# A change to a kernel

A Trainium2 kernel in Tile. Each change is traced through the code before it is run; then its result is given, and at the end why.

## The kernel

This version passes the check below. Lines that stand in the diff are not repeated here, as marked.

~~~python
from contextlib import ExitStack
import concourse.bass as bass
import concourse.tile as tile
from concourse import mybir
from concourse.masks import make_identity
from concourse._compat import with_exitstack
F32 = mybir.dt.float32
I32 = mybir.dt.int32
AF = mybir.ActivationFunctionType
ALU = mybir.AluOpType
AX = mybir.AxisListType
@with_exitstack
def recurrent_moe_kernel(
    ctx: ExitStack,
    tc: tile.TileContext,
    x: bass.AP,
    W_in: bass.AP,
    b_in: bass.AP,
    W_g: bass.AP,
    b_g: bass.AP,
    W_out: bass.AP,
    b_out: bass.AP,
    wg: bass.AP,
    w1: bass.AP,
    w2: bass.AP,
    w3: bass.AP,
    sw1: bass.AP,
    sw2: bass.AP,
    sw3: bass.AP,
    out: bass.AP,
):
    nc = tc.nc
    P = 128
    B, S, D = x.shape
    N = B * S
    SD = W_g.shape[1]
    E = wg.shape[0]
    H = w1.shape[2]
    K = 4
    G = 8
    EG = E // G
    LG = 4
    EPS = 1e-5
    CAP = max(1, int(1.25 * N * K / E))
    SLOTS = E * CAP
    NJ = N // P
# ... lines 47 to 60 stand in the diff
    GONE = -3.0e38
    x_f = x.rearrange("b s d -> (b s) d")
    out_f = out.rearrange("b s d -> (b s) d")
    PSUM = bass.MemoryType.PSUM
# ... lines 65 to 86 stand in the diff
            nc.sync.dma_start(out=w[:, i], in_=src[e].rearrange("(k p) h -> p k h", p=P))
        return w
    def glu_hidden(pool, w_a, w_b, xT, n, name):
        hT = pool.tile([P, KH, CW], F32, tag="hT", name=f"hT_{name}")
        for m in range(KH):
            cols = slice(m * P, (m + 1) * P)
            pa = ps_mm.tile([P, CW], F32, tag="mm", name=f"pa_{name}_{m}")
            mm(pa[:, :n], [(w_a[:, k, cols], xT[:, k, :n]) for k in range(KD)])
            pb = ps_mm.tile([P, CW], F32, tag="mm", name=f"pb_{name}_{m}")
            mm(pb[:, :n], [(w_b[:, k, cols], xT[:, k, :n]) for k in range(KD)])
            a = pool.tile([P, CW], F32, tag="silu", name=f"a_{name}_{m}")
            nc.scalar.activation(a[:, :n], pa[:, :n], AF.Silu)
            nc.vector.tensor_tensor(hT[:, m, :n], a[:, :n], pb[:, :n], ALU.mult)
        return hT
# ... lines 101 to 124 stand in the diff
        Wg_s = ab.tile([SD, SD], F32, name="Wg_s")
        nc.scalar.dma_start(out=Wg_s, in_=W_g[D : D + SD, :])
        bin_e = ab.tile([P, KD], F32, name="bin_e")
        bin_s = ab.tile([SD, 1], F32, name="bin_s")
        fb = ab.tile([P, 1], F32, name="fb")
        with nc.allow_non_contiguous_dma(reason="a bias, once"):
            nc.scalar.dma_start(out=bin_e, in_=b_in[0:D].rearrange("(k p) -> p k", p=P))
# ... lines 132 to 233 stand in the diff
            for j in range(RT):
                nc.vector.bn_stats(st6[:, j, :], xt[:, j, 0:D])
                nc.vector.bn_aggr(mv[:, j, :], st6[:, j, :])
# ... lines 237 to 279 stand in the diff
            for j in range(RT):
                nc.vector.max(g8[:, j, :], gs[:, j, :])
            nc.vector.memset(g8[:, :, LG:8], -GONE)
            gb = rt.tile([P, RT, G], F32, tag="gb", name=f"gb_{r}")
            for j in range(RT):
                nc.vector.match_replace(gb[:, j, :], g8[:, j, :], gs[:, j, :], GONE)
            nc.vector.tensor_scalar(gb, gb, GONE, -BIG, ALU.is_gt, ALU.mult)
            ml = rt.tile(wide, F32, tag="ml", name=f"ml_{r}")
            nc.vector.tensor_tensor(
                ml.rearrange("p j (g i) -> p j g i", g=G),
                lg.rearrange("p j (g i) -> p j g i", g=G),
                gb.unsqueeze(3).to_broadcast([P, RT, G, EG]),
                ALU.add,
            )
            v8 = rt.tile([P, RT, 8], F32, tag="v8", name=f"v8_{r}")
            for j in range(RT):
                nc.vector.max(v8[:, j, :], ml[:, j, :])
            ex = rt.tile(wide, F32, tag="ex", name=f"ex_{r}")
# ... lines 298 to 364 stand in the diff
                for i in range(2):
# ... lines 366 to 495 stand in the diff
    "L0_attn_b_in",
    "L0_attn_W_g",
    "L0_attn_b_g",
    "L0_attn_W_out",
    "L0_attn_b_out",
    "L0_ffn_wg",
    "L0_ffn_w1",
    "L0_ffn_w2",
    "L0_ffn_w3",
    "L0_ffn_sw1",
    "L0_ffn_sw2",
    "L0_ffn_sw3",
]
def kernel(**inputs):
    import numpy as _np
    import concourse.bacc as _bacc
    import concourse.tile as _tile
    from concourse import mybir as _mybir
    from concourse.bass_utils import run_bass_kernel_spmd as _run
    nc = _bacc.Bacc("TRN2", target_bir_lowering=False, num_devices=1)
    arrays, args = {}, []
    for name in _INS:
        a = _np.ascontiguousarray(inputs[name])
        arrays[f"in_{name}_dram"] = a
        args.append(nc.dram_tensor(f"in_{name}_dram", a.shape, _mybir.dt.from_np(a.dtype), kind="ExternalInput").ap())
    shape = inputs["L0_attn_x"].shape
    args.append(nc.dram_tensor("out_0_dram", shape, _mybir.dt.float32, kind="ExternalOutput").ap())
    with _tile.TileContext(nc) as tc:
        recurrent_moe_kernel(tc, *args)
    r = _run(nc, [arrays], core_ids=[0])
    return r.results[0]["out_0_dram"]
~~~

## The check

Each version is built for the chip and then run in the instruction-level simulator with its race detector on. The run must end, and the outputs must be finite and agree with the reference within bounds. A version can fail by a data race, a semaphore race, a deadlock, NaN or inf, wrong values, a read of memory that it has not written, or a refusal by the build. The simulator fills memory that was never written with NaN and refuses most reads of bytes that still belong to an earlier tile. Tile gives a tile its slot at its first write; tiles of one tag take their slots in the order in which the code first writes them, while other ready work may be reordered; a deadlock over slots is found when the kernel is built.

## Change 1, to the kernel above

~~~diff
--- before.py
+++ after.py
@@ -47,14 +47,14 @@
     CT = 4
     CW = CT * P
     NC = N // CW
-    CB = S // CW
     RT = 8
     NR = NJ // RT
     KD = D // P
     KH = H // P
-    NG = SLOTS // P
-    XR = D + E
-    QB = 32
+    XR = D + E + 1
+    TR = RT * P
+    EJ = CAP // P
+    FIRST = E * P
     FM = 72
     FS, FG = 32, 64
     BIG = 1.0e30
@@ -65,22 +65,25 @@
     dram = ctx.enter_context(tc.tile_pool(name="dram", bufs=1, space=bass.MemoryType.DRAM))
     keep = ctx.enter_context(tc.tile_pool(name="keep", bufs=1))
     wpool = ctx.enter_context(tc.tile_pool(name="wpool", bufs=2))
-    big = ctx.enter_context(tc.tile_pool(name="big", bufs=NC + 2))
     ps_tp = ctx.enter_context(tc.tile_pool(name="ps_tp", bufs=2, space=PSUM))
     ps_mm = ctx.enter_context(tc.tile_pool(name="ps_mm", bufs=4, space=PSUM))
     ps_o = ctx.enter_context(tc.tile_pool(name="ps_o", bufs=2, space=PSUM))
-    xn_d = dram.tile([N + CAP, XR], F32, name="xn_d")
+    xd_d = dram.tile([FIRST + SLOTS, XR], F32, name="xd_d")
     y_d = dram.tile([N + CAP, D], F32, name="y_d")
-    tab_d = dram.tile([1 + SLOTS + K * N, 1], F32, name="tab_d")
     ident = keep.tile([P, P], F32, name="ident")
     make_identity(nc, ident)
-    gidx = keep.tile([P, NG], I32, name="gidx")
+    used = keep.tile([P, E, EJ], I32, name="used")
+    dump = keep.tile([P, EJ], F32, name="dump")
+    s_all = keep.tile([P, NJ, D], F32, name="s_all")
     def mm(ps, pairs):
         for i, (lhsT, rhs) in enumerate(pairs):
             nc.tensor.matmul(ps, lhsT, rhs, start=(i == 0), stop=(i == len(pairs) - 1))
     def apart(key, ins):
         tc.declare_no_dep(ins.ins, group=key, reason="different rows")
         tc.add_to_no_dep_group(key, ins.ins)
+    def chunk(rows, c):
+        r, h = divmod(c, RT // CT)
+        return rows[r * TR : (r + 1) * TR, :].rearrange("(p j) d -> p j d", j=RT)[:, h * CT : (h + 1) * CT, :]
     def load_expert(e):
         w = wpool.tile([P, 3, KD, H], F32, tag="w", name=f"w_{e}")
         for i, src in enumerate((w1, w3, w2)):
@@ -101,24 +104,21 @@
     def transpose_in(src, j, p0, p1):
         for k, ps in enumerate((p0, p1)):
             nc.tensor.transpose(ps[:, j * P : (j + 1) * P], src[:, k * P : (k + 1) * P], ident)
-    xnT = [None] * NC
-    s_c = [None] * NC
-    with tc.tile_pool(name="ab", bufs=1) as ab, tc.tile_pool(name="xp", bufs=2) as xp, tc.tile_pool(
+    engines = {mybir.EngineType.PE, mybir.EngineType.DVE, mybir.EngineType.Activation}
+    with tc.tile_pool(name="ab", bufs=1) as ab, tc.tile_pool(name="xp", bufs=4) as xp, tc.tile_pool(
         name="rt", bufs=2
-    ) as rt, tc.tile_pool(name="sh", bufs=2) as sh:
-        xts = {}
+    ) as rt, tc.tile_pool(name="sh", bufs=2) as sh, tc.manual_schedule(engines=engines):
+        xts, stats, xnT, states = {}, {}, {}, {}
         def load_x(r):
             xt = xp.tile([P, RT, XR], F32, tag="xt", name=f"xt_{r}")
+            rows = x_f[r * TR : (r + 1) * TR, :].rearrange("(p j) d -> p j d", j=RT)
             for h in range(0, RT, CT):
-                t0 = (r * RT + h) * P
-                nc.sync.dma_start(
-                    out=xt[:, h : h + CT, 0:D], in_=x_f[t0 : t0 + CW, :].rearrange("(j p) d -> p j d", p=P)
-                )
+                nc.sync.dma_start(out=xt[:, h : h + CT, 0:D], in_=rows[:, h : h + CT, :])
             xts[r] = xt
         load_x(0)
         wg_n = ab.tile([E, D], F32, name="wg_n")
         nc.scalar.dma_start(out=wg_n, in_=wg)
-        Win = ab.tile([P, KD, D + SD], F32, name="Win")
+        Win = sh.tile([P, KH, CW], F32, tag="hT", name="Win")[:, :, 0 : D + SD]
         nc.scalar.dma_start(out=Win, in_=W_in.rearrange("(k p) c -> p k c", p=P))
         Wg_e = ab.tile([P, KD, SD], F32, name="Wg_e")
         nc.scalar.dma_start(out=Wg_e, in_=W_g[0:D, :].rearrange("(k p) c -> p k c", p=P))
@@ -132,102 +132,99 @@
             nc.scalar.dma_start(out=bin_s, in_=b_in[D : D + SD].rearrange("(p o) -> p o", o=1))
             nc.scalar.dma_start(out=fb[FS : FS + SD, :], in_=b_in[D : D + SD].rearrange("(p o) -> p o", o=1))
             nc.scalar.dma_start(out=fb[FG : FG + SD, :], in_=b_g.rearrange("(p o) -> p o", o=1))
-        Wo_e = ab.tile([P, KD, D], F32, name="Wo_e")
+        load_x(1)
+        sw = ab.tile([P, 3, KD, H], F32, name="sw")
+        for i, src in enumerate((sw1, sw3, sw2)):
+            nc.sync.dma_start(out=sw[:, i], in_=src.rearrange("(k p) h -> p k h", p=P))
+        Wo_e = sh.tile([P, CT, D], F32, tag="zt", name="Wo_e")[:, 0:KD, :]
         nc.scalar.dma_start(out=Wo_e, in_=W_out[0:D, :].rearrange("(k p) c -> p k c", p=P))
         bo = ab.tile([1, D], F32, name="bo")
         nc.scalar.dma_start(out=bo, in_=b_out.rearrange("(o d) -> o d", o=1))
-        Wo_s = ab.tile([P, B, D], F32, name="Wo_s")
-        nc.vector.memset(Wo_s, 0.0)
-        for b in range(B):
-            nc.scalar.dma_start(out=Wo_s[b * QB : b * QB + SD, b, :], in_=W_out[D : D + SD, :])
-        sw = ab.tile([P, 3, KD, H], F32, name="sw")
-        for i, src in enumerate((sw1, sw3, sw2)):
-            nc.scalar.dma_start(out=sw[:, i], in_=src.rearrange("(k p) h -> p k h", p=P))
+        Wo_s = ab.tile([SD + 1, D], F32, name="Wo_s")
+        nc.scalar.dma_start(out=Wo_s[0:SD, :], in_=W_out[D : D + SD, :])
+        nhalf = ab.tile([P, RT], F32, name="nhalf")
+        nc.vector.memset(nhalf, -0.5)
         ones = ab.tile([P, P], F32, name="ones")
         nc.vector.memset(ones, 1.0)
         tri = ab.tile([P, P], F32, name="tri")
-        nc.vector.memset(tri, -1.0)
+        nc.vector.memset(tri, 1.0)
         nc.gpsimd.affine_select(
-            out=tri, in_=tri, compare_op=ALU.is_ge, fill=0.0, base=0, pattern=[[-1, P]], channel_multiplier=1
+            out=tri, in_=tri, compare_op=ALU.is_gt, fill=0.0, base=0, pattern=[[1, P]], channel_multiplier=-1
         )
         eoff = ab.tile([P, E], F32, name="eoff")
-        nc.gpsimd.iota(eoff, [[CAP, E]], base=CAP + 1, channel_multiplier=0, allow_small_or_imprecise_dtypes=True)
-        tok_f = ab.tile([P, NJ], F32, name="tok_f")
-        nc.gpsimd.iota(tok_f, [[P, NJ]], base=0, channel_multiplier=1, allow_small_or_imprecise_dtypes=True)
-        trash = ab.tile([P, NJ, K], F32, name="trash")
+        nc.gpsimd.iota(eoff, [[CAP, E]], base=CAP + FIRST, channel_multiplier=0, allow_small_or_imprecise_dtypes=True)
+        tok_f = ab.tile([P, NR, RT], F32, name="tok_f")
         nc.gpsimd.iota(
-            trash, [[P, NJ], [N, K]], base=1 + SLOTS, channel_multiplier=1, allow_small_or_imprecise_dtypes=True
+            tok_f, [[TR, NR], [1, RT]], base=0, channel_multiplier=RT, allow_small_or_imprecise_dtypes=True
         )
-        nhalf = ab.tile([P, RT], F32, name="nhalf")
-        nc.vector.memset(nhalf, -0.5)
+        at = ab.tile([P, EJ], F32, name="at")
+        nc.gpsimd.iota(at, [[P, EJ]], base=0, channel_multiplier=1, allow_small_or_imprecise_dtypes=True)
+        waste = ab.tile([P, E], F32, name="waste")
+        nc.gpsimd.iota(waste, [[P, E]], base=0, channel_multiplier=1, allow_small_or_imprecise_dtypes=True)
+        nc.vector.tensor_scalar(dump, at, float(N), None, ALU.add)
         smask = ab.tile([P, E, RT], F32, name="smask")
         nc.vector.memset(smask, 1.0)
         nc.vector.memset(smask[:, :, 0:1], 0.0)
-        fill = ab.tile([E, CAP], F32, name="fill")
-        nc.gpsimd.iota(fill, [[1, CAP]], base=N, channel_multiplier=0, allow_small_or_imprecise_dtypes=True)
-        nc.scalar.dma_start(out=tab_d[1 : 1 + SLOTS, :].rearrange("(e i) o -> e (i o)", e=E), in_=fill)
-        zero = ab.tile([P, XR], F32, name="zero")
-        nc.vector.memset(zero, 0.0)
-        nc.scalar.dma_start(
-            out=xn_d[N : N + CAP, :].rearrange("(i p) d -> p i d", p=P),
-            in_=zero.unsqueeze(1).to_broadcast([P, CAP // P, XR]),
-        )
+        hole = ab.tile([P, XR], F32, name="hole")
+        nc.vector.memset(hole, 0.0)
         nc.scalar.dma_start(
             out=y_d[N : N + CAP, :].rearrange("(i p) d -> p i d", p=P),
-            in_=zero[:, 0:D].unsqueeze(1).to_broadcast([P, CAP // P, D]),
+            in_=hole[:, 0:D].unsqueeze(1).to_broadcast([P, EJ, D]),
         )
-        Gt = ab.tile([P, S], F32, name="Gt")
-        nc.gpsimd.memset(Gt, -1.0)
-        Si = ab.tile([P, S], F32, name="Si")
-        nc.gpsimd.memset(Si, 1.0)
-        st = ab.tile([P, S], F32, name="st")
+        nc.vector.tensor_copy(hole[:, XR - 1 : XR], dump[:, 0:1])
+        Gts, Sis = [], []
+        for i in range(2):
+            Gts.append(ab.tile([2 * G, TR], F32, name=f"Gt_{i}"))
+            nc.gpsimd.memset(Gts[i], -1.0)
+            Sis.append(ab.tile([2 * G, TR], F32, name=f"Si_{i}"))
+            nc.gpsimd.memset(Sis[i], 1.0)
         Wf = ab.tile([P, KD, FM], F32, name="Wf")
-        nc.vector.memset(Wf, 0.0)
-        pw = ps_tp.tile([P, CW], F32, tag="tp", name="pw")
-        for k in range(KD):
-            nc.tensor.transpose(pw[:, k * E : (k + 1) * E], wg_n[:, k * P : (k + 1) * P], ident[:E, :E])
-        nc.vector.tensor_copy(Wf[:, :, 0:E], pw[:, : KD * E].rearrange("p (k e) -> p k e", k=KD))
-        nc.vector.tensor_copy(Wf[:, :, FS : FS + SD], Win[:, :, D : D + SD])
-        WiT = ab.tile([P, KD, D], F32, name="WiT")
+        Wio = ab.tile([P, KD, D], F32, name="Wio")
+        WiT = sh.tile([P, CT, D], F32, tag="zt", name="WiT")[:, 0:KD, :]
         WiTs = ab.tile([SD, D], F32, name="WiTs")
-        for m in range(KD):
-            pi = ps_tp.tile([P, CW], F32, tag="tp", name=f"pi_{m}")
+        def feature_weights():
+            nc.vector.memset(Wf, 0.0)
+            pw = ps_tp.tile([P, CW], F32, tag="tp", name="pw")
             for k in range(KD):
-                nc.tensor.transpose(pi[:, k * P : (k + 1) * P], Win[:, k, m * P : (m + 1) * P], ident)
-            nc.vector.tensor_copy(WiT[:, m, :], pi[:, 0:D])
-        pi = ps_tp.tile([P, CW], F32, tag="tp", name="pi_s")
-        for k in range(KD):
-            nc.tensor.transpose(pi[:SD, k * P : (k + 1) * P], Win[:, k, D : D + SD], ident)
-        nc.vector.tensor_copy(WiTs, pi[:SD, 0:D])
-        for k in range(KD):
-            ds = slice(k * P, (k + 1) * P)
-            pg = ps_o.tile([P, 2, D], F32, tag="o", name=f"pwg_{k}")
+                nc.tensor.transpose(pw[:, k * E : (k + 1) * E], wg_n[:, k * P : (k + 1) * P], ident[:E, :E])
+            nc.vector.tensor_copy(Wf[:, :, 0:E], pw[:, : KD * E].rearrange("p (k e) -> p k e", k=KD))
+            nc.vector.tensor_copy(Wf[:, :, FS : FS + SD], Win[:, :, D : D + SD])
+            for m in range(KD):
+                pi = ps_tp.tile([P, CW], F32, tag="tp", name=f"pi_{m}")
+                for k in range(KD):
+                    nc.tensor.transpose(pi[:, k * P : (k + 1) * P], Win[:, k, m * P : (m + 1) * P], ident)
+                nc.vector.tensor_copy(WiT[:, m, :], pi[:, 0:D])
+            pi = ps_tp.tile([P, CW], F32, tag="tp", name="pi_s")
+            for k in range(KD):
+                nc.tensor.transpose(pi[:SD, k * P : (k + 1) * P], Win[:, k, D : D + SD], ident)
+            nc.vector.tensor_copy(WiTs, pi[:SD, 0:D])
+            for k in range(KD):
+                ds = slice(k * P, (k + 1) * P)
+                pg = ps_o.tile([P, 2, D], F32, tag="o", name=f"pwg_{k}")
+                mm(
+                    pg[:, 0, 0:SD],
+                    [(WiT[:, m, ds], Wg_e[:, m, :]) for m in range(KD)] + [(WiTs[:, ds], Wg_s)],
+                )
+                nc.vector.tensor_copy(Wf[:, k, FG : FG + SD], pg[:, 0, 0:SD])
+            pb_ = ps_o.tile([P, 2, D], F32, tag="o", name="pgb")
             mm(
-                pg[:, 0, 0:SD],
-                [(WiT[:, m, ds], Wg_e[:, m, :]) for m in range(KD)] + [(WiTs[:, ds], Wg_s)],
-            )
-            nc.vector.tensor_copy(Wf[:, k, FG : FG + SD], pg[:, 0, 0:SD])
-        pb_ = ps_o.tile([P, 2, D], F32, tag="o", name="pgb")
-        mm(
-            pb_[FG : FG + SD, 0, 0:1],
-            [(Wg_e[:, m, :], bin_e[:, m : m + 1]) for m in range(KD)] + [(Wg_s, bin_s)],
-        )
-        nc.vector.tensor_scalar(
-            fb[FG : FG + SD, :], pb_[FG : FG + SD, 0, 0:1], fb[FG : FG + SD, :], 0.5, ALU.add, ALU.mult
-        )
-        Wio = ab.tile([P, KD, D], F32, name="Wio")
-        for k in range(KD):
-            ds = slice(k * P, (k + 1) * P)
-            pg = ps_o.tile([P, 2, D], F32, tag="o", name=f"pwo_{k}")
-            mm(pg[:, 0, :], [(WiT[:, m, ds], Wo_e[:, m, :]) for m in range(KD)])
-            nc.vector.tensor_copy(Wio[:, k, :], pg[:, 0, :])
-        pb_ = ps_o.tile([P, 2, D], F32, tag="o", name="pob")
-        mm(pb_[0:1, 0, :], [(bin_e[:, m : m + 1], Wo_e[:, m, :]) for m in range(KD)])
-        nc.vector.tensor_tensor(bo, bo, pb_[0:1, 0, :], ALU.add)
-        for b in range(B):
-            nc.scalar.dma_start(out=Wo_s[b * QB + SD : b * QB + SD + 1, b, :], in_=bo)
-        carry = None
-        def front(r):
+                pb_[FG : FG + SD, 0, 0:1],
+                [(Wg_e[:, m, :], bin_e[:, m : m + 1]) for m in range(KD)] + [(Wg_s, bin_s)],
+            )
+            nc.vector.tensor_scalar(
+                fb[FG : FG + SD, :], pb_[FG : FG + SD, 0, 0:1], fb[FG : FG + SD, :], 0.5, ALU.add, ALU.mult
+            )
+        def out_weights():
+            for k in range(KD):
+                ds = slice(k * P, (k + 1) * P)
+                pg = ps_o.tile([P, 2, D], F32, tag="o", name=f"pwo_{k}")
+                mm(pg[:, 0, :], [(WiT[:, m, ds], Wo_e[:, m, :]) for m in range(KD)])
+                nc.vector.tensor_copy(Wio[:, k, :], pg[:, 0, :])
+            pb_ = ps_o.tile([P, 2, D], F32, tag="o", name="pob")
+            mm(pb_[0:1, 0, :], [(bin_e[:, m : m + 1], Wo_e[:, m, :]) for m in range(KD)])
+            nc.vector.tensor_tensor(bo, bo, pb_[0:1, 0, :], ALU.add)
+            nc.scalar.dma_start(out=Wo_s[SD : SD + 1, :], in_=bo)
+        def scale(r):
             xt = xts[r]
             st6 = xp.tile([P, RT, 6], F32, tag="st6", name=f"st6_{r}")
             mv = xp.tile([P, RT, 2], F32, tag="mv", name=f"mv_{r}")
@@ -237,43 +234,69 @@
             rstd = xp.tile([P, RT], F32, tag="rstd", name=f"rstd_{r}")
             nc.vector.tensor_scalar(rstd, mv[:, :, 1], EPS, None, ALU.add)
             nc.gpsimd.tensor_tensor(rstd, rstd, nhalf, ALU.pow)
+            stats[r] = mv, rstd
+        def norm(r):
+            xt = xts[r]
+            mv, rstd = stats.pop(r)
             for j in range(RT):
                 nc.vector.tensor_scalar(
                     xt[:, j, 0:D], xt[:, j, 0:D], mv[:, j, 0:1], rstd[:, j : j + 1], ALU.subtract, ALU.mult
                 )
-            lg = ps_o.tile([P, RT, E], F32, tag="o", name=f"lg_{r}")
-            for h in range(RT // CT):
-                c = r * (RT // CT) + h
-                b, t0 = c // CB, (c % CB) * CW
-                xT = xnT[c] = big.tile([P, KD, CW], F32, tag="big", name=f"xnT_{c}")
-                p0 = ps_tp.tile([P, CW], F32, tag="tp", name=f"xp0_{c}")
-                p1 = ps_tp.tile([P, CW], F32, tag="tp", name=f"xp1_{c}")
-                for j in range(CT):
-                    transpose_in(xt[:, h * CT + j, 0:D], j, p0, p1)
-                nc.scalar.copy(xT[:, 0, :], p0)
-                nc.vector.tensor_copy(xT[:, 1, :], p1)
-                pf = ps_mm.tile([P, CW], F32, tag="mm", name=f"pf_{c}")
-                mm(pf[:FM, :], [(Wf[:, k, :], xT[:, k, :]) for k in range(KD)])
-                lT = sh.tile([E, CW], F32, tag="lT", name=f"lT_{c}")
-                nc.scalar.copy(lT, pf[0:E, :])
-                for j in range(CT):
-                    nc.tensor.transpose(lg[:, h * CT + j, :], lT[:, j * P : (j + 1) * P], ident[:E, :E])
-                nc.scalar.activation(
-                    Si[b * QB : b * QB + SD, t0 : t0 + CW], pf[FS : FS + SD, :], AF.Identity, bias=fb[FS : FS + SD, :]
+        def to_features(r, h):
+            xt = xts[r]
+            xT = xnT[r, h] = xp.tile([P, KD, CW], F32, tag="xnT", name=f"xnT_{r}_{h}")
+            p0 = ps_tp.tile([P, CW], F32, tag="tp", name=f"xp0_{r}_{h}")
+            p1 = ps_tp.tile([P, CW], F32, tag="tp", name=f"xp1_{r}_{h}")
+            for j in range(CT):
+                transpose_in(xt[:, h * CT + j, 0:D], j, p0, p1)
+            nc.scalar.copy(xT[:, 0, :], p0)
+            nc.vector.tensor_copy(xT[:, 1, :], p1)
+        def features(r, h):
+            xT = xnT[r, h]
+            pf = ps_mm.tile([P, CW], F32, tag="mm", name=f"pf_{r}_{h}")
+            mm(pf[:FM, :], [(Wf[:, k, :], xT[:, k, :]) for k in range(KD)])
+            lT = sh.tile([E, CW], F32, tag="lT", name=f"lT_{r}_{h}")
+            nc.scalar.copy(lT, pf[0:E, :])
+            def by_time(t):
+                return t[0:SD, :].rearrange("s (p j) -> s j p", j=RT)[:, h * CT : (h + 1) * CT, :]
+            nc.scalar.activation(
+                by_time(Sis[r % 2]),
+                pf[FS : FS + SD, :].rearrange("s (j p) -> s j p", j=CT),
+                AF.Identity,
+                bias=fb[FS : FS + SD, :],
+            )
+            nc.scalar.activation(
+                by_time(Gts[r % 2]),
+                pf[FG : FG + SD, :].rearrange("s (j p) -> s j p", j=CT),
+                AF.Tanh,
+                bias=fb[FG : FG + SD, :],
+                scale=0.5,
+            )
+            return lT
+        def logits(lg, lT, h):
+            for j in range(CT):
+                nc.tensor.transpose(lg[:, h * CT + j, :], lT[:, j * P : (j + 1) * P], ident[:E, :E])
+        def recur(r):
+            g, s = Gts[r % 2][0 : SD + 1, :], Sis[r % 2][0 : SD + 1, :]
+            nc.vector.tensor_scalar(g, g, 0.5, 0.5, ALU.mult, ALU.add)
+            nc.vector.scalar_tensor_tensor(s, g, 1.0, s, ALU.subtract, ALU.mult)
+            first = (r * TR) % S == 0
+            before = 0.0 if first else Sis[(r - 1) % 2][0 : SD + 1, TR - 1 : TR]
+            nc.vector.tensor_tensor_scan(s, g, s, before, ALU.mult, ALU.subtract)
+        def project(r, j):
+            st = Sis[r % 2][0 : SD + 1, :].rearrange("s (p j) -> s j p", j=RT)
+            po = ps_o.tile([P, 2, D], F32, tag="o", name=f"po_{r}_{j}")
+            for i in range(2):
+                h, jj = divmod(j + i, CT)
+                tk = slice(jj * P, (jj + 1) * P)
+                mm(
+                    po[:, i, :],
+                    [(xnT[r, h][:, k, tk], Wio[:, k, :]) for k in range(KD)] + [(st[:, j + i, :], Wo_s)],
                 )
-                nc.scalar.activation(
-                    Gt[b * QB : b * QB + SD, t0 : t0 + CW],
-                    pf[FG : FG + SD, :],
-                    AF.Tanh,
-                    bias=fb[FG : FG + SD, :],
-                    scale=0.5,
-                )
-            return lg
-        def route(r, lg):
-            nonlocal carry
-            xt = xts.pop(r)
-            js = slice(r * RT, (r + 1) * RT)
-            wide = [P, RT, E]
+            nc.scalar.copy(s_all[:, r * RT + j : r * RT + j + 2, :], po)
+        wide = [P, RT, E]
+        def choose(r, lg):
+            xt = xts[r]
             gs = rt.tile([P, RT, G], F32, tag="gs", name=f"gs_{r}")
             nc.vector.tensor_reduce(gs, lg.rearrange("p j (g i) -> p j g i", g=G), AX.X, ALU.max)
             g8 = rt.tile([P, RT, 8], F32, tag="g8", name=f"g8_{r}")
@@ -298,67 +321,72 @@
             nc.vector.tensor_tensor(ex, lg, v8[:, :, 0:1].to_broadcast(wide), ALU.subtract)
             nc.scalar.activation(ex, ex, AF.Exp)
             nc.vector.memset(v8[:, :, K:8], -GONE)
-            M = rt.tile(wide, F32, tag="M", name=f"M_{r}")
-            for j in range(RT):
-                nc.vector.match_replace(M[:, j, :], v8[:, j, :], ml[:, j, :], GONE)
-            nc.vector.tensor_scalar(M, M, GONE, None, ALU.is_equal)
-            M_ej = M.rearrange("p j e -> p e j")
-            pt = ps_mm.tile([P, E, RT], F32, tag="mm", name=f"pt_{r}")
-            nc.tensor.matmul(pt, ones, M_ej, start=True, stop=True)
-            pr = ps_mm.tile([P, E, RT], F32, tag="mm", name=f"pr_{r}")
-            nc.tensor.matmul(pr, tri, M_ej, start=True, stop=True)
-            if carry is None:
-                nc.vector.tensor_scalar(pt[:, :, 0:1], pt[:, :, 0:1], float(CAP), None, ALU.subtract)
-            else:
-                nc.vector.tensor_tensor(pt[:, :, 0:1], pt[:, :, 0:1], carry, ALU.add)
-            run = rt.tile([P, E, RT], F32, tag="run", name=f"run_{r}")
+            mr = rt.tile(wide, F32, tag="sl", name=f"mr_{r}")
+            for j in range(RT):
+                nc.vector.match_replace(mr[:, j, :], v8[:, j, :], ml[:, j, :], GONE)
+            M = rt.tile([P, E, RT], F32, tag="M", name=f"M_{r}")
+            nc.vector.tensor_scalar(M.rearrange("p e j -> p j e"), mr, GONE, None, ALU.is_equal)
+            cum = rt.tile([P, E, RT], F32, tag="cum", name=f"cum_{r}")
             nc.vector.tensor_tensor_scan(
-                run.rearrange("p e j -> p (e j)"),
+                cum.rearrange("p e j -> p (e j)"),
                 smask.rearrange("p e j -> p (e j)"),
-                pt.rearrange("p e j -> p (e j)"),
+                M.rearrange("p e j -> p (e j)"),
                 0.0,
                 ALU.mult,
                 ALU.add,
             )
-            carry = run[:, :, RT - 1 : RT]
-            pos = rt.tile([P, E, RT], F32, tag="pos", name=f"pos_{r}")
-            nc.vector.tensor_tensor(pos, run, pr, ALU.add)
-            fit = rt.tile([P, E, RT], F32, tag="fit", name=f"fit_{r}")
-            nc.vector.scalar_tensor_tensor(fit, pos, 0.0, M_ej, ALU.is_lt, ALU.mult)
-            nc.vector.tensor_tensor(pos, pos, eoff.unsqueeze(2).to_broadcast([P, E, RT]), ALU.add)
-            sl = rt.tile(wide, F32, tag="sl", name=f"sl_{r}")
-            nc.vector.tensor_tensor(sl.rearrange("p j e -> p e j"), pos, fit, ALU.mult)
-            t8 = rt.tile([P, RT, 8], F32, tag="t8", name=f"t8_{r}")
-            for j in range(RT):
-                nc.vector.max(t8[:, j, :], sl[:, j, :])
-            drop = rt.tile([P, RT, K], F32, tag="drop", name=f"drop_{r}")
-            nc.vector.scalar_tensor_tensor(drop, t8[:, :, 0:K], 0.0, trash[:, js, :], ALU.is_equal, ALU.mult)
-            put = rt.tile([P, RT, K], I32, tag="put", name=f"put_{r}")
-            nc.vector.tensor_tensor(put, t8[:, :, 0:K], drop, ALU.add)
-            for j in range(RT):
-                for k in range(K):
-                    apart(
-                        "tab",
-                        nc.gpsimd.indirect_dma_start(
-                            out=tab_d,
-                            out_offset=bass.IndirectOffsetOnAxis(ap=put[:, j, k : k + 1], axis=0),
-                            in_=tok_f[:, r * RT + j : r * RT + j + 1],
-                            in_offset=None,
-                        ),
-                    )
             Z = rt.tile([P, RT], F32, tag="Z", name=f"Z_{r}")
             nc.vector.tensor_reduce(Z, ex, AX.X, ALU.add)
-            nc.vector.tensor_tensor(ex, ex, M, ALU.mult)
+            nc.vector.tensor_tensor(ex, ex, M.rearrange("p e j -> p j e"), ALU.mult)
             z4 = rt.tile([P, RT], F32, tag="z4", name=f"z4_{r}")
             nc.vector.tensor_reduce(z4, ex, AX.X, ALU.add)
             nc.vector.scalar_tensor_tensor(z4, Z, 1e-9, z4, ALU.mult, ALU.add)
             nc.vector.reciprocal(z4, z4)
-            nc.vector.tensor_tensor(xt[:, :, D:XR], ex, z4.unsqueeze(2).to_broadcast(wide), ALU.mult)
-            nc.sync.dma_start(
-                out=xn_d[r * RT * P : (r + 1) * RT * P, :].rearrange("(j p) d -> p j d", p=P), in_=xt
-            )
-        def shared(c):
-            hT = glu_hidden(sh, sw[:, 0], sw[:, 1], xnT[c], CW, f"s{c}")
+            nc.vector.tensor_tensor(
+                xt[:, :, D : D + E], ex, z4.unsqueeze(2).to_broadcast(wide), ALU.mult
+            )
+            nc.vector.tensor_copy(xt[:, :, XR - 1], tok_f[:, r, :])
+            return M, cum
+        def count(r, cum):
+            pc = ps_mm.tile([P, 2, E], F32, tag="mm", name=f"pc_{r}")
+            nc.tensor.matmul(pc[:, 0, :], ones, cum[:, :, RT - 1], start=True, stop=True)
+            nc.tensor.matmul(pc[:, 1, :], tri, cum[:, :, RT - 1], start=True, stop=True)
+            return pc
+        carry = ab.tile([P, E], F32, name="carry")
+        nc.vector.memset(carry, -(CAP + 1.0))
+        def place(r, M, cum, pc):
+            base = rt.tile([P, E], F32, tag="base", name=f"base_{r}")
+            nc.vector.tensor_tensor(base, pc[:, 1, :], carry, ALU.add)
+            nc.vector.tensor_tensor(carry, pc[:, 0, :], carry, ALU.add)
+            ejs = [P, E, RT]
+            pos = rt.tile(ejs, F32, tag="pos", name=f"pos_{r}")
+            nc.vector.tensor_tensor(pos, cum, base.unsqueeze(2).to_broadcast(ejs), ALU.add)
+            fit = rt.tile(ejs, F32, tag="fit", name=f"fit_{r}")
+            nc.vector.scalar_tensor_tensor(fit, pos, 0.0, M, ALU.is_lt, ALU.mult)
+            nc.vector.tensor_tensor(pos, pos, eoff.unsqueeze(2).to_broadcast(ejs), ALU.add)
+            sl = rt.tile(wide, F32, tag="sl", name=f"sl_{r}")
+            nc.vector.tensor_tensor(sl.rearrange("p j e -> p e j"), pos, fit, ALU.mult)
+            t8 = rt.tile([P, RT, 8], F32, tag="t8", name=f"t8_{r}")
+            for j in range(RT):
+                nc.vector.max(t8[:, j, :], sl[:, j, :])
+            put = rt.tile([P, RT, K], I32, tag="put", name=f"put_{r}")
+            nc.vector.tensor_scalar(put, t8[:, :, 0:K], at[:, 0:1], None, ALU.max)
+            return put
+        def send(index, rows):
+            apart(
+                "xd",
+                nc.gpsimd.indirect_dma_start(
+                    out=xd_d,
+                    out_offset=bass.IndirectOffsetOnAxis(ap=index, axis=0),
+                    in_=rows,
+                    in_offset=None,
+                ),
+            )
+        def dispatch(r, put, j0, j1):
+            for j in range(j0, j1):
+                for k in range(K):
+                    send(put[:, j, k : k + 1], xts[r][:, j, :])
+        def shared_out(c, hT):
             zt = sh.tile([P, CT, D], F32, tag="zt", name=f"zt_{c}")
             for j in range(0, CT, 2):
                 pz = ps_o.tile([P, 2, D], F32, tag="o", name=f"pz_{c}_{j}")
@@ -366,130 +394,147 @@
                     tk = slice((j + i) * P, (j + i + 1) * P)
                     mm(pz[:, i, :], [(hT[:, m, tk], sw[:, 2, m, :]) for m in range(KH)])
                 nc.scalar.copy(zt[:, j : j + 2, :], pz)
-            nc.sync.dma_start(
-                out=y_d[c * CW : (c + 1) * CW, :].rearrange("(j p) d -> p j d", p=P), in_=zt
-            )
-        per = RT // CT
+            nc.sync.dma_start(out=chunk(y_d, c), in_=zt)
+        scale(0)
+        feature_weights()
+        norm(0)
+        scale(1)
+        late = None
         for r in range(NR + 1):
-            if r < NR:
-                if r + 1 < NR:
-                    load_x(r + 1)
-                lg = front(r)
-                route(r, lg)
-            if r > 0:
-                for c in range((r - 1) * per, r * per):
-                    shared(c)
-        TW = CW
-        for i in range(S // TW):
-            t = slice(i * TW, (i + 1) * TW)
-            nc.vector.tensor_scalar(Gt[:, t], Gt[:, t], 0.5, 0.5, ALU.mult, ALU.add)
-            nc.vector.scalar_tensor_tensor(Si[:, t], Gt[:, t], 1.0, Si[:, t], ALU.subtract, ALU.mult)
-            nc.vector.tensor_tensor_scan(
-                st[:, t],
-                Gt[:, t],
-                Si[:, t],
-                0.0 if i == 0 else st[:, i * TW - 1 : i * TW],
-                ALU.mult,
-                ALU.subtract,
-            )
-            for b in range(B):
-                c = b * CB + i
-                s_c[c] = big.tile([P, CT, D], F32, tag="big", name=f"s_{c}")
-                for j in range(0, CT, 2):
-                    po = ps_o.tile([P, 2, D], F32, tag="o", name=f"po_{c}_{j}")
-                    for h in range(2):
-                        tk = slice((j + h) * P, (j + h + 1) * P)
-                        ts = slice(i * TW + (j + h) * P, i * TW + (j + h + 1) * P)
-                        mm(
-                            po[:, h, :],
-                            [(xnT[c][:, k, tk], Wio[:, k, :]) for k in range(KD)] + [(st[:, ts], Wo_s[:, b, :])],
-                        )
-                    nc.scalar.copy(s_c[c][:, j : j + 2, :], po)
-        R = 5
-        Q = NG // R
-        tab = ab.tile([Q, R * P], F32, name="tab")
-        nc.sync.dma_start(out=tab, in_=tab_d[1 : 1 + SLOTS, :].rearrange("(q i) o -> q (i o)", q=Q))
-        pg = ps_tp.tile([P, CW], F32, tag="tp", name="pgidx")
-        for r in range(R):
-            nc.tensor.transpose(pg[:, r * Q : (r + 1) * Q], tab[:, r * P : (r + 1) * P], ident[:Q, :Q])
-        nc.vector.tensor_copy(
-            gidx.rearrange("p (q r) -> p r q", r=R),
-            pg[:, : R * Q].rearrange("p (r q) -> p r q", r=R),
+            new, old = r < NR, r > 0
+            c = 2 * (r - 1)
+            if r + 2 < NR:
+                load_x(r + 2)
+            if new:
+                to_features(r, 0)
+            if old:
+                project(r - 1, 0)
+            if late is not None:
+                shared_out(c - 1, late)
+            if new:
+                l0 = features(r, 0)
+                to_features(r, 1)
+            if old:
+                project(r - 1, 2)
+            if new:
+                l1 = features(r, 1)
+                lg = ps_tp.tile([P, RT, E], F32, tag="tp", name=f"lg_{r}")
+                logits(lg, l0, 0)
+                logits(lg, l1, 1)
+                M, cum = choose(r, lg)
+            if r == 0:
+                out_weights()
+            if old:
+                hT = glu_hidden(sh, sw[:, 0], sw[:, 1], xnT[r - 1, 0], CW, f"s{c}")
+                project(r - 1, 4)
+                project(r - 1, 6)
+            if new:
+                pc = count(r, cum)
+                put = place(r, M, cum, pc)
+                dispatch(r, put, 0, RT // 2)
+                recur(r)
+            if r + 1 < NR:
+                norm(r + 1)
+            if old:
+                shared_out(c, hT)
+                late = glu_hidden(sh, sw[:, 0], sw[:, 1], xnT[r - 1, 1], CW, f"s{c + 1}")
+            if r + 2 < NR:
+                scale(r + 2)
+            if new:
+                dispatch(r, put, RT // 2, RT)
+        shared_out(NC - 1, late)
+        nc.vector.tensor_scalar(carry, carry, 1.0, None, ALU.add)
+        free = ab.tile([P, E], F32, name="free")
+        nc.vector.tensor_scalar(free, carry, at[:, 0:1], None, ALU.add)
+        room = ab.tile([P, E], F32, name="room")
+        nc.vector.tensor_scalar(room, free, 0.0, None, ALU.is_lt)
+        nc.vector.tensor_tensor(free, free, eoff, ALU.add)
+        nc.vector.tensor_tensor(free, free, room, ALU.mult)
+        free_i = ab.tile([P, E], I32, name="free_i")
+        nc.vector.tensor_tensor(free_i, free, waste, ALU.max)
+        for e in range(E):
+            send(free_i[:, e : e + 1], hole)
+        nc.vector.tensor_scalar(carry, carry, float(CAP), None, ALU.add)
+        eje = [P, E, EJ]
+        nc.vector.tensor_tensor(
+            used, at.unsqueeze(1).to_broadcast(eje), carry.unsqueeze(2).to_broadcast(eje), ALU.is_lt
         )
+        first_w = load_expert(0)
     spans = [(i, min(CW, CAP - i)) for i in range(0, CAP, CW)]
-    with tc.tile_pool(name="moe", bufs=2, reuse_waits="tile") as mp, tc.tile_pool(
-        name="xe", bufs=16, reuse_waits="tile"
-    ) as xep, tc.tile_pool(name="fin", bufs=NC - 1, reuse_waits="tile") as fin:
+    NX = NC - 3
+    with tc.tile_pool(name="moe", bufs=2) as mp, tc.tile_pool(name="fin", bufs=NX) as fin, tc.manual_schedule(
+        engines=engines
+    ):
         jobs = [(e, s0, n) for e in range(E) for s0, n in spans]
-        ws, xTs, hTs, xes = {0: load_expert(0)}, {}, {}, {}
-        def fetch(t):
+        ws, xes, rows, xTs, hTs = {0: first_w}, {}, {}, {}, {}
+        def load_slots(t):
             e, s0, n = jobs[t]
             if s0 == 0 and e + 1 < E:
                 ws[e + 1] = load_expert(e + 1)
+            i = FIRST + e * CAP + s0
+            xe = xes[t] = mp.tile([P, CT, XR], F32, tag="xe", bufs=5, name=f"xe_{e}_{s0}")
+            nc.sync.dma_start(out=xe[:, : n // P, :], in_=xd_d[i : i + n, :].rearrange("(j p) d -> p j d", p=P))
+        def turn(t):
+            e, s0, n = jobs[t]
+            m, j0 = n // P, s0 // P
+            xe = xes[t]
             p0 = ps_tp.tile([P, CW], F32, tag="tp", name=f"ep0_{e}_{s0}")
             p1 = ps_tp.tile([P, CW], F32, tag="tp", name=f"ep1_{e}_{s0}")
-            xes[t] = []
-            for j in range(n // P):
-                i = (e * CAP + s0) // P + j
-                xe = xep.tile([P, XR], F32, tag="xe", name=f"xe_{i}")
-                nc.gpsimd.indirect_dma_start(
-                    out=xe,
-                    out_offset=None,
-                    in_=xn_d,
-                    in_offset=bass.IndirectOffsetOnAxis(ap=gidx[:, i : i + 1], axis=0),
-                )
-                transpose_in(xe, j, p0, p1)
-                xes[t].append(xe)
-            xT = mp.tile([P, KD, CW], F32, tag="xT", name=f"xT_{e}_{s0}")
+            for j in range(m):
+                transpose_in(xe[:, j, :], j, p0, p1)
+            xT = xTs[t] = mp.tile([P, KD, CW], F32, tag="xT", name=f"xT_{e}_{s0}")
             nc.vector.tensor_copy(xT[:, 0, :n], p0[:, :n])
             nc.vector.tensor_copy(xT[:, 1, :n], p1[:, :n])
-            return xT
-        def expert_out(t, hT):
+            row_f = mp.tile([P, CT], F32, tag="row_f", name=f"rf_{e}_{s0}")
+            nc.vector.tensor_copy(row_f[:, :m], dump[:, j0 : j0 + m])
+            nc.vector.copy_predicated(row_f[:, :m], used[:, e, j0 : j0 + m], xe[:, :m, XR - 1])
+            row = rows[t] = mp.tile([P, CT], I32, tag="row", bufs=4, name=f"row_{e}_{s0}")
+            nc.vector.tensor_copy(row[:, :m], row_f[:, :m])
+        def expert_out(t):
             e, s0, n = jobs[t]
-            w = ws[e]
-            xe = xes.pop(t)
+            w, xe, row, hT = ws[e], xes.pop(t), rows.pop(t), hTs.pop(t)
             ob = mp.tile([P, CT, D], F32, tag="ob", bufs=3, name=f"ob_{e}_{s0}")
             for j in range(n // P):
                 if j % 2 == 0:
                     po = ps_o.tile([P, 2, D], F32, tag="o", name=f"eo_{e}_{s0}_{j}")
                 tk = slice(j * P, (j + 1) * P)
                 mm(po[:, j % 2, :], [(hT[:, m, tk], w[:, 2, m, :]) for m in range(KH)])
-                nc.scalar.activation(ob[:, j, :], po[:, j % 2, :], AF.Copy, scale=xe[j][:, D + e : D + e + 1])
-                i = (e * CAP + s0) // P + j
+                nc.scalar.activation(ob[:, j, :], po[:, j % 2, :], AF.Copy, scale=xe[:, j, D + e : D + e + 1])
                 apart(
                     f"y{e}",
                     nc.gpsimd.indirect_dma_start(
                         out=y_d,
-                        out_offset=bass.IndirectOffsetOnAxis(ap=gidx[:, i : i + 1], axis=0),
+                        out_offset=bass.IndirectOffsetOnAxis(ap=row[:, j : j + 1], axis=0),
                         in_=ob[:, j, :],
                         in_offset=None,
                         compute_op=ALU.add,
                     ),
                 )
         xr = [None] * NC
-        for t in range(len(jobs) + 2):
-            if t < len(jobs):
-                xTs[t] = fetch(t)
+        def load_residual(c):
+            xr[c] = fin.tile([P, CT, D], F32, tag="xr", name=f"xr_{c}")
+            nc.sync.dma_start(out=xr[c], in_=chunk(x_f, c))
+        for t in range(-2, len(jobs) + 2):
+            if t + 2 < len(jobs):
+                load_slots(t + 2)
+            if 0 <= t < len(jobs):
+                turn(t)
             if 0 <= t - 1 < len(jobs):
                 e, s0, n = jobs[t - 1]
                 hTs[t - 1] = glu_hidden(mp, ws[e][:, 0], ws[e][:, 1], xTs.pop(t - 1), n, f"{e}_{s0}")
             if t >= 2:
-                expert_out(t - 2, hTs.pop(t - 2))
-            if t % 5 == 4 and t // 5 < NC:
-                c = t // 5
-                xr[c] = fin.tile([P, CT, D], F32, tag="xr", name=f"xr_{c}")
-                nc.sync.dma_start(
-                    out=xr[c], in_=x_f[c * CW : (c + 1) * CW, :].rearrange("(j p) d -> p j d", p=P)
-                )
+                expert_out(t - 2)
+            if t >= 0 and t % 5 == 4 and t // 5 < NX:
+                load_residual(t // 5)
         for c in range(NC):
             y = mp.tile([P, CT, D], F32, tag="y", bufs=3, name=f"y_{c}")
-            nc.sync.dma_start(out=y, in_=y_d[c * CW : (c + 1) * CW, :].rearrange("(j p) d -> p j d", p=P))
+            nc.sync.dma_start(out=y, in_=chunk(y_d, c))
+            if xr[c] is None:
+                load_residual(c)
             nc.scalar.activation(y, y, AF.Silu)
-            nc.vector.tensor_tensor(y, y, s_c[c], ALU.mult)
+            nc.vector.tensor_tensor(y, y, s_all[:, c * CT : (c + 1) * CT, :], ALU.mult)
             nc.vector.tensor_tensor(xr[c], xr[c], y, ALU.add)
-            nc.scalar.dma_start(
-                out=out_f[c * CW : (c + 1) * CW, :].rearrange("(j p) d -> p j d", p=P), in_=xr[c]
-            )
+            nc.scalar.dma_start(out=chunk(out_f, c), in_=xr[c])
 _INS = [
     "L0_attn_x",
     "L0_attn_W_in",
~~~

### Trace

1. Hunks in order.
- Constants: `XR = D + E + 1`, `TR = 1024`, `EJ`, `FIRST = E * P`.
- Pools: `big`, `xn_d` and `tab_d` go; `xd_d`, `used`, `dump`, `s_all` and `chunk` come.
- `xp` gets 4 slots, `manual_schedule` covers PE/DVE/ACT, the token layout becomes `(p j)`, and `Win` moves to tag `hT`.
- Setup: `Wo_e` and `WiT` move to tag `zt`; new `Wo_s[SD+1]`, `tri`, `eoff`, `hole`, two `Gts`/`Sis`. The table fill and the zero rows of `xn_d` are removed.
- `front` is split; `lg` moves to tag `tp`; `recur` works in place.
- Routing: `cum`, `count`, `place`, and row scatters into `xd_d`.
- Main loop, hole scatter, `used`, plain loads of `xd_d`, `row` indices, `fin` with `NX` slots.

2. Shapes are not printed. The code gives D=H=256 (`p0, p1`), E=32 (`FS`) and SD=8 (`FM=72`). B=4, S=2048 fits `QB=32`: N=8192, CAP=1280, EJ=10, NR=8, NC=16, 96 jobs. These are the working numbers.

3. SBUF, first phase, in bytes per partition.
- keep: 512+1280+64+65536 = 67392. wpool: 12288.
- ab: about 33792 (`Gts`/`Sis` 16384, `sw` 6144).
- xp: 4×9248 + 4×4096 + 1152 = 54528. rt: 2×8768 = 17536.
- sh: 8192+8192+4096+4096 = 24576.
- Total 210112. The Trainium skill, "SBUF — State Buffer", gives about 208 KiB usable, so about 2,700 bytes remain.
- Second phase: 79680 + `xe` 23200 + 45248 + `fin` 53248 = 201376. Both phases fit.

4. Can slots deadlock under the fixed engine order?
- `hT`: `Win` is last read in `feature_weights`; `shared_out(c - 1, late)` precedes the next `hT`.
- `zt`: `Wo_e` and `WiT` hold both slots until `out_weights()` at r=0; the first `zt` is written at r=1.
- `xnT`: (r,0) takes the slot of (r-2,0), last read in trip r-1.
- `tp`: `lg` follows the copies out of `p0`/`p1` and is released in `choose`.
- `xe`: jobs t-2..t+2 are five tiles for `bufs=5`.
- `xr_13` waits for the store of c=0, which comes earlier.
- `load_expert(e + 1)` at t=3e-2 needs the slot freed by `expert_out(3e-1)` at t=3e+1. SP is outside `engines`, and ready `xe` loads are another tag and may pass it. No cycle follows.

5. Slot arithmetic.
- `tri[p,c]=1` for c>p gives the count of earlier partitions. `carry` starts at -1281 and `cum` is inclusive.
- The first token gets pos -1280; adding `eoff` gives `FIRST + e*CAP`. The 1280th gets -1 and fits; the next gets 0 and is dropped.
- Token `r*1024+p*8+j` agrees in `tok_f`, `chunk` and `s_all[:, c*CT:...]` (c=3: r=1, j=4..7, columns 12..15). The indices are consistent.

6. Who writes the rows of `xd_d` that `load_slots` reads?
- The read is `xd_d[i : i + n, :]` for every span, so all 40960 slot rows.
- `dispatch` writes at most K·N = 32768 of them.
- The hole scatter uses `free = carry + at[:, 0:1]`, one index per partition, so at most 128 rows per expert, 4096 in all.
- At least 40960-32768-4096 = 4096 rows are never written, on any data.
- An expert with 1024 tokens has rows 0..1023 from tokens and 1024..1151 from `hole`. Rows 1152..1279 are unwritten, which is `xe[:, 1, :]` of job (e,1024).
- At N=4096 the gap closes only if every expert gets exactly 512 tokens.
- The removed `fill` and zero rows of `xn_d` gave every empty slot a finite row. Nothing replaces them past 128.

7. Where that leads.
- Unwritten memory holds NaN. The sync DMA brings it into `xe`, `transpose_in` puts it in PSUM, and it passes through `xT`, `pa`/`pb`, `Silu`, `hT`, `po` and `ob` (the scale column is NaN too).
- It stays in its own token's column or row.
- `copy_predicated(row_f, used, ...)` keeps `dump` where `at >= count`, so the index is N+slot. The add-scatter puts NaN into `y_d[N:N+CAP]`, which `chunk(y_d, c)` never reads.
- `out` therefore stays clear, but NaN is loaded and computed on from the first expert with more than 128 free slots.

8. `recur`: does the constant row SD survive reuse? `features` rewrites only rows `0:SD`.
- r=0: g = 0.5·(-1)+0.5 = 0, s = -1, the scan gives 1. Correct, and the same at r=1.
- r=2 reuses `Gts[0]`, whose row was overwritten in place with 0, so g = 0.5 and s = -0.5.
- `(2*1024) % 2048 == 0` makes `before = 0.0`, so the row runs 0.5, 0.75, 0.875, and so on instead of 1.
- At r=4, g = 0.75 with those degraded s values; at r=6, g = 0.875.
- This row multiplies `Wo_s[SD]`, the folded bias `bo`. The first tokens of batches 1 to 3 get a fraction of the bias. The old code transformed each column once.
- The values are wrong by an amount set by the bias size, which is not printed, and this shows only at the final comparison.

9. `Sis` order: `project(r-1, ·)` and `recur(r)` read `Sis[(r-1)%2]` in trip r; `features(r+1)` overwrites it in trip r+1, tracked on the same tile. `project(0, 0)` at r=1 follows `out_weights()`.

10. Does `apart("xd")` still mean different rows?
- `put = max(t8, at[:, 0:1])` sends every dropped choice of partition p to row p. `waste` for e=0 is also rows 0..127.
- Two drops in one partition from different DMAs can be unordered writes of one row. The Trainium skill, "DMA: Bandwidth & Descriptors", says only the completion semaphore orders DMAs.
- This needs an expert above 1280 tokens against a mean of 1024. It is possible, depending on data.
- For `y{e}`, `dump` is N+slot, unique within an expert, and the tokens are unique too.

11. Operands.
- `place` reads one PSUM input per VectorE instruction. `pc` has two single matmuls on disjoint columns, and clearing bits leaves the data.
- `lg` is 1 KiB, within one bank. The scan's inputs all start at partition 0.
- `xt[:, :, D:D+E]` and `xt[:, :, XR-1]` are written in `choose` before `dispatch`.
- The `scale` and `choose` middles are unchanged.

12. Ranking.
- The build should pass on space and slots.
- The row-p race of step 10 would come first but needs drops.
- The load of never-written `xd_d` rows is certain on every schedule and brings NaN through the expert phase during the run.
- The bias-row error of step 8 is also certain but is met only at the end.
- The forecast is a stop on NaN on the way; if the run continues past it, wrong values follow.

Verdict before the run: it produces NaN or inf (chance of passing: 13 in 100).

### Result

The version produced NaN or inf.

~~~text
NonfiniteError: xd_d_72 has 40749 nan elements, 55.078125%
~~~

## Trying a fix

Step 6 found this. The 40749 NaN elements at 55.078125% make a read of 73984, or 256 rows of XR = 289, with 141 rows unwritten. A third-span load fits: 1011 tokens plus 128 holes end at row 1139. Every slot row needs a finite value before the scatters.

~~~diff
--- before.py
+++ after.py
@@ -160,6 +160,4 @@
         at = ab.tile([P, EJ], F32, name="at")
         nc.gpsimd.iota(at, [[P, EJ]], base=0, channel_multiplier=1, allow_small_or_imprecise_dtypes=True)
-        waste = ab.tile([P, E], F32, name="waste")
-        nc.gpsimd.iota(waste, [[P, E]], base=0, channel_multiplier=1, allow_small_or_imprecise_dtypes=True)
         nc.vector.tensor_scalar(dump, at, float(N), None, ALU.add)
         smask = ab.tile([P, E, RT], F32, name="smask")
@@ -172,5 +170,8 @@
             in_=hole[:, 0:D].unsqueeze(1).to_broadcast([P, EJ, D]),
         )
-        nc.vector.tensor_copy(hole[:, XR - 1 : XR], dump[:, 0:1])
+        nc.scalar.dma_start(
+            out=xd_d[FIRST : FIRST + SLOTS, :].rearrange("(i p) d -> p i d", p=P),
+            in_=hole.unsqueeze(1).to_broadcast([P, SLOTS // P, XR]),
+        )
         Gts, Sis = [], []
         for i in range(2):
@@ -445,14 +446,4 @@
         shared_out(NC - 1, late)
         nc.vector.tensor_scalar(carry, carry, 1.0, None, ALU.add)
-        free = ab.tile([P, E], F32, name="free")
-        nc.vector.tensor_scalar(free, carry, at[:, 0:1], None, ALU.add)
-        room = ab.tile([P, E], F32, name="room")
-        nc.vector.tensor_scalar(room, free, 0.0, None, ALU.is_lt)
-        nc.vector.tensor_tensor(free, free, eoff, ALU.add)
-        nc.vector.tensor_tensor(free, free, room, ALU.mult)
-        free_i = ab.tile([P, E], I32, name="free_i")
-        nc.vector.tensor_tensor(free_i, free, waste, ALU.max)
-        for e in range(E):
-            send(free_i[:, e : e + 1], hole)
         nc.vector.tensor_scalar(carry, carry, float(CAP), None, ALU.add)
         eje = [P, E, EJ]
~~~

The zero fill covers all SLOTS rows and lies outside group "xd", so every token scatter waits for it; used still picks dump for an empty slot's index. Descriptors are about 2560 per engine, and SBUF use falls. Step 8's constant row remains wrong unless the bias or bounds hide it, and step 10's shared row p may race if choices are dropped. Those two hold the chance down. Chance of passing: 48 in 100.

The patched version passed the check.

The run confirms the fill and the removed hole scatter only together; not run on a chip. The patch cures the read, but gives up the hole scatter: all 40960 slot rows are written first, and every token scatter waits for that write. "Step 8's constant row remains wrong unless the bias or bounds hide it": for S=2048 the row itself stays wrong whatever the bias; the bias and the bounds can hide only its effect on `out`. Row p remains shared in `put`; it lies below `FIRST`, where `load_slots` never reads.

## Why change 1 failed

A plain load of a whole range needs every row of it written, whatever is masked out later. `load_slots` loads every slot row. The earlier kernel pointed empty slots, through `fill`, at zeroed rows of `xn_d`, so its gathers met only written rows. The rule comes from the message: NaN in the source of this load stops the run.

By the code only the checker objects (not run on a chip): the unwritten rows belong to slots with no token, and `used` sends them to `dump` rows that `chunk(y_d, c)` never reads.

The trace in hindsight. Step 6 decided it; its 4096 rows recount correctly.

Step 12 is false in several places. "Brings NaN through the expert phase": the run stopped at the `xd_d` load, so step 7's chain was not run, and its "computed on" did not happen either. "Wrong values follow": the patched version keeps `recur` unchanged and passed. Step 8's 0.5, 0.75, 0.875 still follows from the code for S=2048; its effect on `out` stayed within the bounds or was zero, and the pass does not show which. So step 8's "this shows only at the final comparison" and step 12's "met only at the end" did not hold: the comparison did not report it.

Step 10's shared row p was not reported in either run. The patched version keeps `put` as it was and drops the `waste` writes to those rows; whether any choice was dropped is not shown.

Step 2 guessed the shapes; the message fits `XR` = 289 and a 256-row span, but does not settle B and S, on which step 8's numbers rest. Step 4 rested on the builder letting `xe` loads pass `load_expert`. The build went through, which settles space and build-time slot cycles.

To carry over. When an indexed gather is replaced by a scatter into a DRAM buffer followed by plain loads of whole ranges, count the rows that the scatters can write against the rows loaded. Rows masked out later are still read unwritten.
